# A change to a kernel

A Trainium2 kernel in raw Bass. Each change is traced through the code before it is run; then its result is given, and at the end why.

## The inputs

From the reference program:

~~~python
kernel_name = 'mk_conv_preact_d2_conv_nchw512_r4_bf2af3'
~~~

The reference program's inputs, by name, type and shape:

~~~text
x: float32 [8, 128, 16, 16]
L0_conv_sin: float32 [256, 16]
L0_conv_cos: float32 [256, 16]
L0_conv_w_qkvo: float32 [512, 128]
L0_conv_b_qkvo: float32 [512]
L0_conv_w_lepe: float32 [128, 1, 5, 5]
L0_conv_b_lepe: float32 [128]
L0_conv_w_proj: float32 [128, 128]
L0_conv_b_proj: float32 [128]
L1_conv_norm_w: float32 [128]
L1_conv_norm_b: float32 [128]
L1_conv_W_in: float32 [128, 32]
L1_conv_conv_w: float32 [64, 1, 4]
L1_conv_conv_b: float32 [64]
L1_conv_W_x: float32 [34, 64]
L1_conv_W_dt: float32 [64, 2]
L1_conv_b_dt: float32 [64]
L1_conv_A_log: float32 [64, 16]
L1_conv_D: float32 [64]
L1_conv_W_out: float32 [32, 64]
L1_conv_proj_w: float32 [128, 128]
L1_conv_proj_b: float32 [128]
L1_conv_skip_scale: float32 [1]
~~~

## The kernel

This version passes the check below. Parts that the changes do not touch are left out, as marked.

~~~python
from contextlib import ExitStack
import concourse.bass as bass
from concourse import mybir
F32 = mybir.dt.float32
BF16 = mybir.dt.bfloat16
ALU = mybir.AluOpType
ACT = mybir.ActivationFunctionType
AX_X = mybir.AxisListType.X
P = 128
B, C, H, W = 8, 128, 16, 16
T = H * W
HEADS, HD = 8, 16
Q, CM = 4, 32
DI, DS, DCONV, DTR = 64, 16, 4, 2
GROUPS, SG, DD = 8, 4, 32
# ... lines 16 to 19 left out
ROUNDS = len(PLACES)
# ... lines 21 to 36 left out
def block_kernel(nc, x, w0, w1, cc, out):
    with ExitStack() as ctx:
        def sb(name, shape, dt=F32):
            return ctx.enter_context(nc.sbuf_tensor(name, shape, dt))
        sems = {}
        def S(name):
            if name not in sems:
                sems[name] = ctx.enter_context(nc.semaphore(name))
            return sems[name]
        X = sb("X", [P, B, T])
# ... lines 47 to 50 left out
        wpatch = sb("wpatch", [P, Q * ROUNDS, CM])
        wtap, wtaps = sb("wtap", [P, DI]), sb("wtaps", [P, DCONV, DI])
        wdt = sb("wdt", [P, P])
        negA0, negA = sb("negA0", [P, GROUPS]), sb("negA", [P, GROUPS])
# ... lines 55 to 69 stand in the diff
        x1sq, gi, ga, nv, lnv, rs, ms = (sb(n, [P, w]) for n, w in (
            ("x1sq", T), ("gi", 2), ("ga", 2), ("nv", 1), ("lnv", 1), ("rs", 1), ("ms", 1)))
        xg, sq, lr, rr, xl = (sb(n, [P, T]) for n in ("xg", "sq", "lr", "rr", "xl"))
        XN = [sb(f"XN_{j}", [P, DCONV - 1 + T]) for j in range(2)]
        XN4 = sb("XN4", [P, Q, T])
        xk = [sb(f"xk_{j}", [P, T]) for j in range(2)]
        xs = [sb(f"xs_{j}", [P, 2, T]) for j in range(2)]
        zs = [sb(f"zs_{j}", [P, 2, T]) for j in range(2)]
# ... lines 78 to 82 left out
        Bs, Cs = ([sb(f"{n}_{k}", [P, 4 * T]) for k in range(SG)] for n in ("Bs", "Cs"))
        dec = [sb(f"dec_{j}", [P, 4, T]) for j in range(4)]
        hst = [sb(f"hst_{j}", [P, 4 * T]) for j in range(4)]
        y2 = sb("y2", [P, 2, T])
        sq2, lr2, rr2, xl2 = (sb(n, [P, T]) for n in ("sq2", "lr2", "rr2", "xl2"))
        F0, F1, F2, Y = (ctx.enter_context(nc.psum_tensor(n, [P, 512], F32)) for n in ("F0", "F1", "F2", "Y"))
        DB = ctx.enter_context(nc.psum_tensor("DB", [P, 4, 2 * T], F32))
        DU, BIN = DB[:, 0:2, :], DB[:, 2:4, :]
        def flat(ap):
            return ap.rearrange("p a t -> p (a t)")
        def wt(name, i=0, n=None, rows=P):
            for tile, table in ((W0s, W0), (W1s, W1), (CCs, CC)):
                if name in table:
                    a, w = table[name]
                    n = w if n is None else n
                    return tile[0:rows, a + i:a + i + n]
# ... lines 99 to 104 stand in the diff
        def segment(works, s):
            for work in works:
                while work[1] == s:
                    work[1] = work[2] + next(work[0], IDLE) * work[3] // 8
        def periods(eng, chains, start, unit, finish):
            weights, front, lepe, mid, tail, back, lead = chains
# ... lines 111 to 136 left out
            for left in (2, 1, 0):
                period(B - 1 - left, (B - 1 - left) % 2, ahead=left)
            finish()
            run([begin(back, B - 1, 1)], 0, SEGMENTS)
# ... lines 141 to 149 stand in the diff
        delta_dram = nc.dram_tensor("delta_scratch", [2, DI, 2, 2 * T], F32).ap()
        bc_dram = nc.dram_tensor("bc_scratch", [2, 2, DS, 2 * 2 * T], F32).ap()
# ... lines 152 to 155 left out
        def _(sp):
            sp.dma_start(X[:, 0:1, :], x_dram[:, 0:1, :]).then_inc(S("x0_loaded"), 16)
# ... lines 158 to 161 left out
            sp.dma_start(X[:, 1:, :], x_dram[:, 1:, :]).then_inc(S("x_loaded"), 16)
# ... lines 163 to 192 left out
            def load_bc(b, j, k):
# ... lines 194 to 197 left out
                for which, (copies, sem) in enumerate(((Bs[k], "b_copied"), (Cs[k], "c_copied"))):
                    rows = bc_dram[j, which, SG * k:SG * k + SG]
                    sp.dma_start(copies[:], rows.unsqueeze(0).broadcast_to([DD, SG, 4 * T])).then_inc(
                        S(f"{sem}_{k}"), 16)
            def load_delta(b, j, kg):
# ... lines 203 to 205 left out
                sp.dma_start(flat(dlt[2 * j + kg][:]), rows.unsqueeze(1).broadcast_to([DD, SG, 4 * T])).then_inc(
                    S(f"delta_copied_{kg}"), 16)
            def tail(b, j):
# ... lines 209 to 212 left out
                spill(b, j)
                yield 19
# ... lines 215 to 225 stand in the diff
                sp.wait_ge(S("delta_out"), 16 * 2)
                load_delta(b, j, 1)
                load_bc(b, j, 3)
            def back(b, j):
                yield 31
                sp.wait_ge(S("f2_read"), b + 2)
                sp.dma_start(out_dram[:, bass.ds(b, 1), :], X[:, bass.ds(b, 1), :]).then_inc(S("stored"), 16)
# ... lines 233 to 244 left out
            sp.wait_ge(S("stored"), 16 * B)
        @block.tensor
        def _(pe):
            mm = nc.tensor.matmul
            def setup():
                pe.wait_ge(S("group_loaded"), 16)
                averages(0, 0, 1, F0)
                pe.wait_ge(S("cc_loaded"), 16)
                pe.wait_ge(S("wqkvo_loaded"), 16)
            def averages(k, lo, hi, bank):
                pe.wait_ge(S("gin_ready"), k + 1)
# ... lines 256 to 264 stand in the diff
                mm(F2[:, 0:P], wt("wdt_in", rows=DTR), wt("wdt_out", rows=DTR), start=True, stop=True)
                mm(F2[:, P:P + 1], wt("pw"), wt("lnb"), start=True, stop=True)
                for kg in range(2):
                    last = mm(F2[:, T + P * kg:T + P * kg + P], wt("wout", P * kg, P), wt("center"),
                              start=True, stop=True)
                last.then_inc(S("wprod_done"), 1)
            def front(b, j):
                yield 1
                pe.wait_ge(S("xg0_ready"), b + 1)
                wait(pe, "kvm_ready", b)
                for i in range(2):
# ... lines 276 to 302 stand in the diff
                yield 28
                pe.wait_ge(S("kvT_ready"), b + 1)
                for blk in range(2):
                    last = mm(F0[:, 0:P], KVT[:, blk, :], KVT[:, 2 + blk, :], start=(blk == 0), stop=(blk == 1))
                last.then_inc(S("kv_done"), 1)
            def lepe(b, j):
                for n, (dy, dx) in enumerate(PLACES):
                    yield (24, 25, 26, 26, 28, 29, 29, 29)[n]
                    if n == 0:
                        pe.wait_ge(S("wpatch_ready"), 1)
                        pe.wait_ge(S("v_shifted"), 16 * len(SHIFTS) * (b + 1))
                        wait(pe, "xl_ready", b)
                    at = dy * WP + dx
                    for q in range(Q):
                        img = V4[:, q, at:at + H * WP].rearrange("p (h w) -> p h w", h=H)
                        last = mm(F1[CM * q:CM * q + CM, 0:T], wpatch[:, ROUNDS * q + n, :],
                                  img[:, :, 0:W],
                                  start=(n == 0), stop=(n == ROUNDS - 1))
                last.then_inc(S("lepe_done"), 1)
# ... lines 322 to 335 stand in the diff
                yield 20
                pe.wait_ge(S("sq_ready"), b + 1)
                mm(F1[:, T:2 * T], wt("mean"), sq[:], start=True, stop=True).then_inc(S("var_done"), 1)
            def quarters(half):
                return XN4[:].rearrange("p (a h) t -> p a h t", h=2)[:, :, half, :]
            def tail(b, j):
                yield 3
                pe.wait_ge(S("xn_shifted"), 16 * DCONV * b)
                wait(pe, "bc_ready", b)
                if isinstance(b, int) and b == 1:
                    pe.wait_ge(S("decay_ready"), SG)
                wait(pe, "f2_read", max(1, b - 1) if isinstance(b, int) else b - 1)
                for half in range(2):
                    last = mm(F2[DI * half:DI * half + DI, :], wtap[:], quarters(half), start=True, stop=True)
                last.then_inc(S("xp_done"), 1)
                yield 6
                pe.wait_ge(S("xs_ready"), b + 1)
                for kg in range(2):
                    for i in range(Q):
                        half, qq = divmod(i, 2)
                        last = mm(F2[CM * i:CM * i + CM, T * kg:T * kg + T], wt("wz", CM * kg, CM),
                                  XN4[:, 2 * qq + half, :], start=True, stop=True)
                last.then_inc(S("z_done"), 1)
                yield 8
                pe.wait_ge(S("zs_ready"), b + 1)
                mm(F2[:], wdt[:], flat(xs[j][:]), start=True, stop=True).then_inc(S("dt_done"), 1)
                yield 11
# ... lines 363 to 369 stand in the diff
                    for q in range(Q):
                        qq, half = divmod(q, 2)
                        last = mm(DB[DI * half:DI * half + DI, q, 0:T], wtaps[CM * q:CM * q + CM, k, :],
                                  XN[j][CM * q:CM * q + CM, k:k + T], start=(k == 0), stop=(k == DCONV - 1))
                last.then_inc(S("xp_done"), 1)
                for kg in range(2):
                    for i in range(Q):
                        half, qq = divmod(i, 2)
                        rows = slice(CM * (2 * qq + half), CM * (2 * qq + half) + CM)
# ... lines 379 to 411 stand in the diff
                for half in range(2):
                    p0 = DI * half + DD * kg
# ... lines 414 to 424 stand in the diff
                        half, qq = divmod(i, 2)
# ... lines 426 to 431 stand in the diff
            def start():
                broadcast_du(0, 0, 0)
            def unit(b, j, g, side, more):
                side()
                if g == SG - 1:
# ... lines 437 to 439 left out
                side()
                side()
                if g >= LAG:
                    collect(b, j, g - LAG)
                elif not isinstance(b, int) or b > 0:
# ... lines 445 to 450 stand in the diff
            periods(pe, (weights, front, lepe, mid, tail, back, lead), start, unit, finish)
        @block.scalar
        def _(act):
# ... lines 454 to 456 left out
            act.dma_start(W0s[:, w0_split:], w0[:, w0_split:]).then_inc(S("w0_loaded"), 16)
# ... lines 458 to 465 left out
            def deviations(k, lo, hi):
                act.wait_ge(S("gnv_ready"), k + 1)
                af(gln[:, lo:hi, :], gnv[:, lo:hi, :], ACT.Ln, bias=wt("eps"), scale=-1.0).then_inc(S("gln_ready"), 1)
                act.wait_ge(S("gln_ready"), k + 1)
                af(grs[:, lo:hi, :], gln[:, lo:hi, :], ACT.Exp, scale=-0.5).then_inc(S("grs_ready"), 1)
            def front(b, j):
                yield 0
                act.wait_ge(S("gms_ready"), 1 if isinstance(b, int) and b == 0 else 2)
                af(xg0[:].unsqueeze(1), X[:, bass.ds(b, 1), :], ACT.Identity, bias=gms[:, bass.ds(b, 1), :],
                   scale=grs[:, bass.ds(b, 1), :]).then_inc(S("xg0_ready"), 1)
# ... lines 476 to 484 stand in the diff
                yield 9
                act.wait_ge(S("vo_done"), b + 1)
                wait(act, "lepe_done", b)
                af(vpad[:, 0:WP * WP].rearrange("p (h w) -> p h w", h=WP)[:, PAD:PAD + H, PAD:PAD + W],
                   F0[:, 0:T].rearrange("p (h w) -> p h w", h=H),
                   ACT.Identity, bias=wt("bqkvo", 2, 1)).then_inc(S("vpad_ready"), 1)
                yield 9
                af(vS[:], F0[:, 0:T], ACT.Identity, bias=wt("bqkvo", 2, 1))
                yield 9
                wait(act, "u3_ready", b - 1)
# ... lines 495 to 507 stand in the diff
                af(zS[j][:], lz[:], ACT.Exp, scale=-1.0).then_inc(S("zS_ready"), 1)
                yield 27
                act.wait_ge(S("kvT_done"), b + 1)
                nc.scalar.copy(flat(KVT[:]), F0[:]).then_inc(S("kvT_ready"), 1)
# ... lines 512 to 522 stand in the diff
                yield 18
                act.wait_ge(S("lnv_ready"), b + 1)
                af(rs[:], lnv[:], ACT.Exp, scale=-0.5).then_inc(S("rs_ready"), 1)
                yield 18
                act.wait_ge(S("gms_ready"), 2)
                act.wait_ge(S("ms_ready"), b + 1)
                af(xg[:].unsqueeze(1), X[:, bass.ds(b, 1), :], ACT.Identity, bias=ms[:], scale=rs[:]).then_inc(
# ... lines 530 to 532 left out
                af(sq[:], F1[:, 0:T], ACT.Square).then_inc(S("sq_ready"), 1)
                yield 20
                act.wait_ge(S("var_done"), b + 1)
                af(lr[:], F1[:, T:2 * T], ACT.Ln, bias=wt("eps")).then_inc(S("lr_ready"), 1)
# ... lines 537 to 544 left out
            def tail(b, j):
# ... lines 546 to 561 left out
                af(F2[:], ab[:], ACT.Exp, scale=-1.0).then_inc(S("em_ready"), 1)
                yield 8
                act.wait_ge(S("em_ready"), b + 1)
                wait(act, "cor_ready", b)
                af(um1[:], F2[:], ACT.Identity, bias=1.0)
                yield 8
                wait(act, "dl1_ready", b)
                af(lnu[:], F2[:], ACT.Ln, bias=1.0).then_inc(S("lnu_ready"), 1)
                yield 11
                act.wait_ge(S("bc_done"), b + 1)
                wait(act, "bc_out", 16 * b)
                nc.scalar.copy(bc[:], F2[0:2 * 2 * DS, :]).then_inc(S("bc_ready"), 1)
                yield 19
# ... lines 575 to 581 stand in the diff
                    rows = slice(DI * half, DI * half + DI)
                    last = af(xs[j][rows], DB[rows, half::2, 0:T], ACT.Silu, bias=wt("convb")[rows])
                last.then_inc(S("xs_ready"), 1)
# ... lines 585 to 591 stand in the diff
                af(um1[:], ab[:], ACT.Exp, scale=-1.0).then_inc(S("em_ready"), 1)
# ... lines 593 to 599 stand in the diff
                yield 25
                act.wait_ge(S("xc2_done"), b + 1)
                af(sq2[:], F2[:, 0:T], ACT.Square).then_inc(S("sq2_ready"), 1)
                yield 31
                act.wait_ge(S("var2_done"), b + 1)
                af(lr2[:], F2[:, T:2 * T], ACT.Ln, bias=wt("eps")).then_inc(S("lr2_ready"), 1)
# ... lines 606 to 611 stand in the diff
                    for half, bank in enumerate((Y, F2)):
                        last = af(dec[g][:, 2 * half:2 * half + 2, 1:T],
                                  bank[:].rearrange("p (a t) -> p a t", a=2)[:, :, 1:T], ACT.Exp,
                                  scale=negA[:, g:g + 1])
                    last.then_inc(S("decay_ready"), 1)
                    return
                wait(act, "h_ready", GROUPS * b + g - 3)
                if g % SG == 0:
                    act.wait_ge(S(f"delta_copied_{g // SG}"), 16 * (b + g // SG))
                af(dec[g % 4][:, :, 1:T], dlt[2 * j + g // SG][:, :, 1:T], ACT.Exp, scale=negA[:, g:g + 1]).then_inc(
# ... lines 622 to 626 left out
            def unit(b, j, g, side, more):
                side()
                side()
                if g + LEAD < GROUPS:
                    if not isinstance(b, int) or b > 0 or g + LEAD >= SG:
                        decay(b, j, g + LEAD)
                elif more:
                    decay(b + 1, 1 - j, g + LEAD - GROUPS)
# ... lines 635 to 643 stand in the diff
            setup()
            periods(act, (weights, front, lepe, mid, tail, back, lead), start, unit, lambda: None)
        @block.gpsimd
        def _(pool):
            tt = nc.gpsimd.tensor_tensor
# ... lines 649 to 651 left out
            for tile in dec:
                nc.gpsimd.memset(tile[:, :, 0:1], 0.0).then_inc(S("borders_zero"), 1)
            pool.wait_ge(S("w0_loaded"), 16)
# ... lines 655 to 666 stand in the diff
                yield 12
                pool.wait_ge(S("u2_ready"), b + 1)
                pool.wait_ge(S("o_ready"), b + 1)
                tt(u3[:], u2[:], oS[j][:], ALU.mult).then_inc(S("u3_ready"), 1)
            def tail(b, j):
                yield 13
                pool.wait_ge(S("cor_ready"), b + 1)
                tt(dl1[:], lnu[:], cor[:], ALU.subtract).then_inc(S("dl1_ready"), 1)
                yield 13
                pool.wait_ge(S("dl1_ready"), b + 1)
                wait(pool, "delta_out", 16 * 2 * b)
                tt(delta[:], dl1[:], rl[:], ALU.add).then_inc(S("delta_ready"), 1)
                pool.wait_ge(S("delta_ready"), b + 1)
                wait(pool, "du_bc", 2 * (b - 1))
                tt(du[j][:], delta[:], flat(xs[j][:]), ALU.mult).then_inc(S("du_ready"), 1)
            def lead(b, j):
                yield from ()
            def back(b, j):
                yield from ()
            def unit(b, j, g, side, more):
# ... lines 687 to 696 stand in the diff
                yield from ()
            periods(pool, (weights, front, lepe, mid, tail, back, lead), lambda: None, unit, lambda: None)
        @block.vector
        def _(dve):
# ... lines 701 to 721 left out
            def variances(k, lo, hi, bank):
# ... lines 723 to 727 left out
                v.tensor_tensor(gsq[:, lo:hi, :], averages, averages, ALU.mult).then_inc(S("gsq_ready"), 1)
# ... lines 729 to 731 left out
            def offsets(k, lo, hi):
                dve.wait_ge(S("grs_ready"), k + 1)
                v.scalar_tensor_tensor(out=gms[:, lo:hi, :], in0=gavg[:, lo:hi, 0:1], scalar=-1.0,
                                       in1=grs[:, lo:hi, :], op0=ALU.mult, op1=ALU.mult).then_inc(S("gms_ready"), 1)
            def weights(b, j):
                yield 0
                dve.wait_ge(S("w0_loaded"), 16)
                dve.wait_ge(S("w1_loaded"), 32)
# ... lines 740 to 772 stand in the diff
                v.tensor_reduce(nmx[:], F0[:, 0:T], AX_X, ALU.max, negate=True).then_inc(S("nmx_ready"), 1)
                yield 19
                dve.wait_ge(S("exp_eff"), b + 1)
                v.reciprocal(rE[:], sumE[:]).then_inc(S("rE_ready"), 1)
# ... lines 777 to 789 stand in the diff
                v.tensor_tensor(KVM[j][:], F0[:, 0:P], wt("head"), ALU.mult).then_inc(S("kvm_ready"), 1)
            def lepe(b, j):
                yield from ()
            def mid(b, j):
                yield 11
                dve.wait_ge(S("res_done"), b + 1)
                dve.wait_ge(S("zS_ready"), b + 1)
                v.tensor_tensor(u1[:], F1[:, T:2 * T], zS[j][:], ALU.mult).then_inc(S("u1_ready"), 1)
                yield 11
                dve.wait_ge(S("lepe_done"), b + 1)
# ... lines 800 to 813 stand in the diff
                                       op0=ALU.mult, op1=ALU.subtract).then_inc(S("nv_ready"), 1)
                yield 18
                dve.wait_ge(S("rs_ready"), b + 1)
                wait(dve, "xg_ready", b)
                v.scalar_tensor_tensor(out=ms[:], in0=ga[:, 0:1], scalar=-1.0, in1=rs[:],
                                       op0=ALU.mult, op1=ALU.mult).then_inc(S("ms_ready"), 1)
                yield 22
                dve.wait_ge(S("rr_ready"), b + 1)
                v.scalar_tensor_tensor(out=xl[:], in0=F1[:, 0:T], scalar=wt("lnw"), in1=rr[:],
                                       op0=ALU.mult, op1=ALU.mult).then_inc(S("xl_ready"), 1)
            def tail(b, j):
                yield 12
                dve.wait_ge(S("lnu_ready"), b + 1)
                wait(dve, "dl1_ready", b)
# ... lines 828 to 837 stand in the diff
                v.tensor_tensor(cor[:], dl1[:], um1[:], ALU.subtract).then_inc(S("cor_ready"), 1)
# ... lines 839 to 843 left out
                v.tensor_tensor(delta[:], dl1[:], rl[:], ALU.add).then_inc(S("delta_ready"), 1)
                dve.wait_ge(S("delta_ready"), b + 1)
                v.tensor_tensor(du[j][:], delta[:], flat(xs[j][:]), ALU.mult).then_inc(S("du_ready"), 1)
# ... lines 847 to 877 stand in the diff
            periods(dve, (weights, front, lepe, mid, tail, back, lead), lambda: None, unit, lambda: None)
def kernel(**inputs):
    import numpy as np
# ... lines 881 to 894 left out
    for n, (py, px) in enumerate(PLACES):
        for k, (y, x) in enumerate(PATCH):
            tap = (py + y, px + x)
            if tap not in placed and 0 <= min(tap) and max(tap) < KS:
                placed.add(tap)
                wlepe[k, :, :, n] = a["L0_conv_w_lepe"][:, 0, tap[0], tap[1]].reshape(Q, CM).T
    wlepe = wlepe.reshape(P, Q * ROUNDS)
    w0 = pack(W0, W0_COLS, {
# ... lines 903 to 909 stand in the diff
    wz[DCONV - 1] = W_in[DI:].T
    for kg in range(2):
        for q in range(Q):
            i = 2 * (q % 2) + q // 2
            wout[CM * q:CM * q + CM, kg, CM * i:CM * i + CM] = W_out[:, CM * kg:CM * kg + CM]
    wbc = np.zeros((2, DI, 2, 2 * DS), f)
    for half in range(2):
# ... lines 917 to 919 left out
    w1 = pack(W1, W1_COLS, {
# ... lines 921 to 923 left out
        "convt": np.tile(a["L1_conv_conv_w"][:, 0, :].T.reshape(1, DCONV * DI), (P, 1)),
        "wzr": np.tile(W_in[DI:].T, (Q, 1)), "convb": col(both(a["L1_conv_conv_b"])),
# ... lines 926 to 931 left out
    ident = np.eye(P, dtype=f)
    head = (c[:, None] // HD == c[None] // HD).astype(f)
    rot = np.zeros((P, P), f)
# ... lines 935 to 955 left out
~~~

## The check

Each version is built for the chip and then run in the instruction-level simulator with its race detector on. The run must end, and the outputs must be finite and agree with the reference within bounds. A version can fail by a data race, a semaphore race, a deadlock, NaN or inf, wrong values, a read of memory that it has not written, or a refusal by the build. The simulator fills memory that was never written with NaN and refuses most reads of bytes that still belong to an earlier tile.

## Change 1, to the kernel above

~~~diff
--- before.py
+++ after.py
@@ -55,15 +55,15 @@
         bout = sb("bout", [P, 1])
         cwout = sb("cwout", [P, 2, P])
         dsel = sb("dsel", [P, 4, CM])
-        xg0, e_qk, r_qk = sb("xg0", [P, T]), sb("e_qk", [P, 2, T]), sb("r_qk", [P, 2, T])
+        xg0, r_qk = sb("xg0", [P, T]), sb("r_qk", [P, 2, T])
         QK, kraw = sb("QK", [P, 2, T]), sb("kraw", [P, T])
-        qsum, Mq, nmx, Ex, sumE, rE, ksum, Mk = (sb(n, [P, w]) for n, w in (
-            ("qsum", 1), ("Mq", P), ("nmx", 1), ("Ex", T), ("sumE", 1), ("rE", 1), ("ksum", 1), ("Mk", P)))
+        qsum, Mq, nmx, sumE, rE, ksum, Mk = (sb(n, [P, w]) for n, w in (
+            ("qsum", 1), ("Mq", P), ("nmx", 1), ("sumE", 1), ("rE", 1), ("ksum", 1), ("Mk", P)))
         vS, oS = sb("vS", [P, T]), [sb(f"oS_{j}", [P, T]) for j in range(2)]
         vpad = sb("vpad", [P, WP * WP + SHIFTS[-1]])
         V4 = sb("V4", [P, Q, WP * WP])
-        t1, t2 = sb("t1", [P, 2, T]), sb("t2", [P, 2, T])
-        QKR = [sb(f"QKR_{j}", [P, 2, T]) for j in range(2)]
+        tq, tk = sb("tq", [P, 2, T]), sb("tk", [P, 2, T])
+        QR = [sb(f"QR_{j}", [P, T]) for j in range(2)]
         lz, zS = sb("lz", [P, T]), [sb(f"zS_{j}", [P, T]) for j in range(2)]
         KVT, KVM = sb("KVT", [P, 4, P]), [sb(f"KVM_{j}", [P, P]) for j in range(2)]
         u1, u2, u3 = sb("u1", [P, T]), sb("u2", [P, T]), sb("u3", [P, T])
@@ -99,6 +99,10 @@
         def wait(eng, name, count):
             if not isinstance(count, int) or count > 0:
                 eng.wait_ge(S(name), count)
+        def halved(b):
+            return isinstance(b, int) and b >= B - HALVED
+        def halves(tile, half):
+            return tile[:, 2 * T * half:2 * T * half + 2 * T]
         def begin(chain, b, j, at=0, rate=8):
             steps = chain(b, j)
             return [steps, at + next(steps, IDLE) * rate // 8, at, rate]
@@ -141,9 +145,10 @@
         SIDES = 4
         SEGMENTS = SIDES * GROUPS
         IDLE = 100 * SEGMENTS
-        PROLOGUE = (((113, 8),), ((59, 4),), ((48, 3), (81, 8), (116, 6)), ((0, 12), (43, 7), (72, 13), (98, 14)), ((15, 6), (39, 11), (85, 7), (112, 10)), ((35, 6),))
-        START = 110
+        PROLOGUE = (((110, 8),), ((64, 8),), ((44, 8), (80, 8), (108, 8)), ((20, 8), (55, 8), (80, 8), (108, 8)), ((17, 8), (44, 8), (81, 8), (108, 8)), ((30, 8),))
+        START = 108
         LAG = 1
+        HALVED = 2
         LEAD = 2
         v_dram = nc.dram_tensor("v_scratch", [P, WP * WP + SHIFTS[-1]], F32).ap()
         xn_dram = nc.dram_tensor("xn_scratch", [P, DCONV - 1 + T], F32).ap()
@@ -215,11 +220,11 @@
                 load_delta(b, j, 0)
                 load_delta(b, j, 1)
             def lead(b, j):
-                yield 1
+                yield 12
                 sp.wait_ge(S("bc_ready"), b + 1)
                 sp.dma_start(bc_dram[j].rearrange("w s (h n) -> h (w s) n", h=2), bc[:]).then_inc(S("bc_out"), 16)
                 load_bc(b, j, 0)
-                yield 15
+                yield 14
                 spill(b, j)
                 load_bc(b, j, 1)
                 load_bc(b, j, 2)
@@ -256,9 +261,9 @@
                 mm(bank[:, 0:2 * (hi - lo)], wt("group"), gin[:, lo:hi, :].rearrange("p b s -> p (b s)"),
                    start=True, stop=True).then_inc(S("gavg_done"), 1)
             def weights(b, j):
-                yield 5
+                yield 2
                 averages(1, 1, B, F2)
-                yield 6
+                yield 2
                 pe.wait_ge(S("gavg_ready"), 2)
                 pe.wait_ge(S("w0_loaded"), 16)
                 pe.wait_ge(S("w1_loaded"), 32)
@@ -276,27 +281,31 @@
                     last = mm(F0[:, T * i:T * i + T], wt("wqkvo", C * i, C), xg0[:], start=True, stop=True)
                 last.then_inc(S("qk_done"), 1)
                 yield 9
-                pe.wait_ge(S("qk_act"), 2 * b + 2)
+                pe.wait_ge(S("q_ready"), b + 1)
+                pe.wait_ge(S("k_ready"), b + 1)
                 for i in range(2):
                     last = mm(F0[:, T * i:T * i + T], wt("wqkvo", C * (2 + i), C), xg0[:], start=True, stop=True)
                 last.then_inc(S("vo_done"), 1)
                 yield 12
-                pe.wait_ge(S("k_ready"), b + 1)
                 pe.wait_ge(S("mq_ready"), b + 1)
                 pe.wait_ge(S("o_ready"), b + 1)
                 mm(F0[:, 0:T], Mq[:], kraw[:], start=True, stop=True).then_inc(S("eff_done"), 1)
-                yield 19
-                pe.wait_ge(S("kk_ready"), b + 1)
-                mm(F0[:], wt("rot"), flat(QK[:]), start=True, stop=True).then_inc(S("rot_done"), 1)
                 yield 22
                 pe.wait_ge(S("mk_ready"), b + 1)
-                pe.wait_ge(S("t2_ready"), b + 1)
                 mm(F0[:, 0:T], Mk[:], QK[:, 0, :], start=True, stop=True).then_inc(S("den_done"), 1)
-                yield 23
-                pe.wait_ge(S("rope_ready"), b + 1)
+                yield 22
+                pe.wait_ge(S("tq_ready"), b + 1)
+                for which, turn in enumerate(("ident", "rot")):
+                    last = mm(F0[:, T:2 * T], wt(turn), tq[:, which, :], start=(which == 0), stop=(which == 1))
+                last.then_inc(S("rope_done"), 1)
+                yield 24
                 pe.wait_ge(S("lz_ready"), b + 1)
+                pe.wait_ge(S("qr_ready"), b + 1)
+                pe.wait_ge(S("tk_ready"), b + 1)
                 for blk in range(2):
-                    nc.tensor.transpose(F0[:, P * blk:P * blk + P], QKR[j][:, 1, P * blk:P * blk + P], wt("ident"))
+                    for which, turn in enumerate(("ident", "rot")):
+                        mm(F0[:, P * blk:P * blk + P], tk[:, which, P * blk:P * blk + P], wt(turn),
+                           start=(which == 0), stop=(which == 1))
                     last = nc.tensor.transpose(F0[:, 2 * P + P * blk:3 * P + P * blk], vS[:, P * blk:P * blk + P],
                                                wt("ident"))
                 last.then_inc(S("kvT_done"), 1)
@@ -322,14 +331,18 @@
             def mid(b, j):
                 yield 9
                 pe.wait_ge(S("kvm_ready"), b + 1)
-                pe.wait_ge(S("rope_ready"), b + 1)
-                mm(F1[:, T:2 * T], KVM[j][:], QKR[j][:, 0, :], start=True, stop=True).then_inc(S("res_done"), 1)
+                pe.wait_ge(S("qr_ready"), b + 1)
+                mm(F1[:, T:2 * T], KVM[j][:], QR[j][:], start=True, stop=True).then_inc(S("res_done"), 1)
                 yield 12
+                pe.wait_ge(S("gms_ready"), 2)
+                pe.wait_ge(S("u2_ready"), b + 1)
+                mm(F1[:, T:2 * T], wt("ident"), X[:, bass.ds(b, 1), :].rearrange("p b t -> p (b t)"), start=True,
+                   stop=False)
                 pe.wait_ge(S("u3_ready"), b + 1)
-                mm(F1[:, 0:T], wt("wproj"), u3[:], start=True, stop=True).then_inc(S("proj_done"), 1)
+                mm(F1[:, T:2 * T], wt("wproj"), u3[:], start=False, stop=True).then_inc(S("proj_done"), 1)
                 yield 17
                 pe.wait_ge(S("gi_ready"), b + 1)
-                mm(F1[:, T:T + 2], wt("groupsum"), gi[:], start=True, stop=True).then_inc(S("g2_done"), 1)
+                mm(F1[:, 0:2], wt("groupsum"), gi[:], start=True, stop=True).then_inc(S("g2_done"), 1)
                 yield 19
                 pe.wait_ge(S("xg_ready"), b + 1)
                 mm(F1[:, 0:T], wt("center"), xg[:], start=True, stop=True).then_inc(S("xc_done"), 1)
@@ -363,7 +376,7 @@
                 pe.wait_ge(S("cor_ready"), b + 1)
                 mm(F2[0:2 * 2 * DS, :], wt("wBC"), flat(xs[j][:]), start=True, stop=True).then_inc(S("bc_done"), 1)
             def lead(b, j):
-                yield 0
+                yield 3
                 pe.wait_ge(S("xn_ready"), b + 1)
                 pe.wait_ge(S("weights_ready"), 1)
                 for k in range(DCONV):
@@ -379,33 +392,45 @@
                         last = mm(Y[CM * i:CM * i + CM, T * kg:T * kg + T], wt("wzr", CM * kg, CM)[rows],
                                   XN[j][rows, DCONV - 1:], start=True, stop=True)
                 last.then_inc(S("z_done"), 1)
-                yield 7
+                yield 6
                 pe.wait_ge(S("f2_read"), 1)
                 pe.wait_ge(S("xs_ready"), b + 1)
                 mm(F2[:], wdt[:], flat(xs[j][:]), start=True, stop=True).then_inc(S("dt_done"), 1)
                 mm(BIN[0:2 * 2 * DS, 1, :], wt("wBC"), flat(xs[j][:]), start=True, stop=True).then_inc(S("bc_done"), 1)
-                yield 21
+                yield 11
                 pe.wait_ge(S("zs_ready"), b + 1)
                 pe.wait_ge(S("delta_ready"), b + 1)
                 for half, bank in enumerate((Y, F2)):
                     last = mm(bank[:], wt("pick")[DI * half:DI * half + DD], delta[DI * half:DI * half + DD, :],
                               start=True, stop=True)
                 last.then_inc(S("delta_bc"), 1)
-            def back(b, j):
-                yield 18
-                pe.wait_ge(S("y2_ready"), b + 1)
+            def skip(b, j):
                 pe.wait_ge(S("xk_ready"), b + 1)
                 pe.wait_ge(S("f2_read"), b + 1)
                 pe.wait_ge(S("bc_ready"), min(b + 3, B) if isinstance(b, int) else b + 3)
-                for kg in range(2):
-                    mm(F2[:, 0:T], cwout[:, kg, :], y2[:, kg, :], start=(kg == 0), stop=False)
-                mm(F2[:, 0:T], wt("center"), xk[j][:], start=False, stop=True).then_inc(S("xc2_done"), 1)
+                mm(F2[:, 0:T], wt("center"), xk[j][:], start=True, stop=False)
+            def back(b, j):
+                if isinstance(b, int) and b == B - 1:
+                    pe.wait_ge(S("y2_ready"), b + 1)
+                    mm(F2[:, 0:T], cwout[:, 1, :], y2[:, 1, :], start=False, stop=True).then_inc(S("xc2_done"), 1)
+                yield 18
+                if not (isinstance(b, int) and b == B - 1):
+                    skip(b, j)
+                    pe.wait_ge(S("y2_ready"), b + 1)
+                    for kg in range(2):
+                        last = mm(F2[:, 0:T], cwout[:, kg, :], y2[:, kg, :], start=False, stop=(kg == 1))
+                    last.then_inc(S("xc2_done"), 1)
                 yield 26
                 pe.wait_ge(S("sq2_ready"), b + 1)
                 mm(F2[:, T:2 * T], wt("mean"), sq2[:], start=True, stop=True).then_inc(S("var2_done"), 1)
                 yield 29
                 pe.wait_ge(S("xl2_ready"), b + 1)
-                mm(F2[:, 0:T], wt("pw"), xl2[:], start=True, stop=True).then_inc(S("proj2_done"), 1)
+                last_batch = isinstance(b, int) and b == B - 1
+                done = mm(F2[:, 0:T], wt("pw"), xl2[:], start=True, stop=last_batch)
+                if not last_batch:
+                    done = mm(F2[:, 0:T], wt("ident"), X[:, bass.ds(b, 1), :].rearrange("p b t -> p (b t)"),
+                              start=False, stop=True)
+                done.then_inc(S("proj2_done"), 1)
             def broadcast_du(b, j, kg):
                 pe.wait_ge(S("du_ready"), b + 1)
                 wait(pe, "b_ready", GROUPS * b + SG * kg)
@@ -414,11 +439,14 @@
                     last = mm(DU[:, half, :], wt("pick")[p0:p0 + DD], du[j][p0:p0 + DD, :], start=True, stop=True)
                 last.then_inc(S("du_bc"), 1)
             def collect(b, j, g):
-                pe.wait_ge(S("hc_ready"), GROUPS * b + g + 1)
+                u = GROUPS * b + g
+                pe.wait_ge(S("hc_ready"), u + 1 if not halved(b) else u)
                 if isinstance(b, int) and b == 0 and g == 0:
                     pe.wait_ge(S("decay_ready"), SG)
                 if g == 0:
                     wait(pe, "y2_ready", b)
+                if isinstance(b, int) and b == B - 1 and g == SG:
+                    pe.wait_ge(S("y2_half"), 1)
                 kg = g // 4
                 if g % 4 == 0:
                     for i in range(Q):
@@ -426,6 +454,13 @@
                         mm(Y[CM * i:CM * i + CM, T * kg:T * kg + T], dsel[:, 2 * half + kg, :], xs[j][:, qq, :],
                            start=True, stop=False)
                 for i in range(Q):
+                    if halved(b) and i == 0:
+                        pe.wait_ge(S("hc_half"), u - GROUPS * (B - HALVED) + 1)
+                    if halved(b) and i == Q // 2:
+                        if u == GROUPS * B - 1:
+                            pe.wait_ge(S("hc_last"), 1)
+                        else:
+                            pe.wait_ge(S("hc_ready"), u + 1)
                     last = mm(Y[CM * i:CM * i + CM, T * kg:T * kg + T], wt("place"),
                               hst[g % 4][:, T * i:T * i + T], start=False, stop=(g % 4 == 3))
                 last.then_inc(S("y_summed"), 1)
@@ -445,6 +480,9 @@
                     collect(b - 1, 1 - j, GROUPS + g - LAG)
                 side()
             def finish():
+                skip(B - 1, 1)
+                pe.wait_ge(S("y2_half"), 1)
+                mm(F2[:, 0:T], cwout[:, 0, :], y2[:, 0, :], start=False, stop=False)
                 for g in range(GROUPS - LAG, GROUPS):
                     collect(B - 1, 1, g)
             setup()
@@ -476,9 +514,12 @@
                 yield 2
                 act.wait_ge(S("qk_done"), b + 1)
                 for i in range(2):
-                    bias, src = wt("bqkvo", i, 1), F0[:, T * i:T * i + T]
-                    af(e_qk[:, i, :], src, ACT.Exp, bias=bias)
-                    af(r_qk[:, i, :], src, ACT.Relu, bias=bias).then_inc(S("qk_act"), 1)
+                    af(r_qk[:, i, :], F0[:, T * i:T * i + T], ACT.Relu, bias=wt("bqkvo", i, 1)).then_inc(
+                        S("qk_relu"), 1)
+                for i in range(2):
+                    act.wait_ge(S("qk_relu"), 2 * b + i + 1)
+                    src = F0[:, T * i:T * i + T]
+                    af(src, src, ACT.Exp, bias=wt("bqkvo", i, 1)).then_inc(S("qk_act"), 1)
                 yield 8
                 act.wait_ge(S("q_ready"), b + 1)
                 af(Mq[:], wt("headq"), ACT.Copy, scale=qsum[:]).then_inc(S("mq_ready"), 1)
@@ -495,13 +536,15 @@
                 af(oS[j][:], F0[:, T:2 * T], ACT.Identity, bias=wt("bqkvo", 3, 1)).then_inc(S("o_ready"), 1)
                 yield 16
                 act.wait_ge(S("nmx_ready"), b + 1)
-                af(Ex[:], F0[:, 0:T], ACT.Exp, bias=nmx[:], accum_out=sumE[:]).then_inc(S("exp_eff"), 1)
+                af(F0[:, T:2 * T], F0[:, 0:T], ACT.Exp, bias=nmx[:], accum_out=sumE[:]).then_inc(S("exp_eff"), 1)
                 yield 18
                 act.wait_ge(S("kk_ready"), b + 1)
                 af(Mk[:], wt("head"), ACT.Copy, scale=ksum[:]).then_inc(S("mk_ready"), 1)
                 yield 20
-                act.wait_ge(S("den_done"), b + 1)
+                act.wait_ge(S("rope_done"), b + 1)
                 wait(act, "u1_ready", b - 1)
+                wait(act, "res_done", b - 1)
+                nc.scalar.copy(QR[j][:], F0[:, T:2 * T]).then_inc(S("qr_ready"), 1)
                 af(lz[:], F0[:, 0:T], ACT.Ln, bias=wt("zeps")).then_inc(S("lz_ready"), 1)
                 yield 27
                 act.wait_ge(S("lz_ready"), b + 1)
@@ -512,11 +555,13 @@
             def lepe(b, j):
                 yield from ()
             def mid(b, j):
-                yield 12
+                yield 13
+                act.wait_ge(S("proj_done"), b + 1)
+                wait(act, "g2_done", b)
+                af(x1sq[:], F1[:, T:2 * T], ACT.Square, bias=wt("bproj"), accum_out=gi[:, 1:2])
                 act.wait_ge(S("gms_ready"), 2)
-                act.wait_ge(S("x1_ready"), b + 1)
-                af(x1sq[:].unsqueeze(1), X[:, bass.ds(b, 1), :], ACT.Square, accum_out=gi[:, 1:2]).then_inc(
-                    S("gi_ready"), 1)
+                af(X[:, bass.ds(b, 1), :], F1[:, T:2 * T].unsqueeze(1), ACT.Identity, bias=wt("bproj"),
+                   accum_out=gi[:, 0:1]).then_inc(S("gi_ready"), 1)
                 yield 18
                 act.wait_ge(S("nv_ready"), b + 1)
                 af(lnv[:], nv[:], ACT.Ln, bias=wt("eps"), scale=-1.0).then_inc(S("lnv_ready"), 1)
@@ -575,7 +620,7 @@
                 wait(act, "xc2_done", b - 1)
                 af(xk[j][:], XN[j][:, DCONV - 1:], ACT.Copy, scale=wt("skip")).then_inc(S("xk_ready"), 1)
             def lead(b, j):
-                yield 0
+                yield 5
                 nc.scalar.preload_act_table_set("silu_and_others")
                 act.wait_ge(S("xp_done"), b + 1)
                 for half in range(2):
@@ -585,7 +630,7 @@
                 act.wait_ge(S("z_done"), b + 1)
                 af(flat(zs[j][:]), Y[:], ACT.Silu).then_inc(S("zs_ready"), 1)
                 nc.scalar.preload_act_table_set("natural_log_exp_and_others")
-                yield 15
+                yield 7
                 act.wait_ge(S("dt_done"), b + 1)
                 af(ab[:], F2[:], ACT.Abs, bias=wt("bdt")).then_inc(S("abs_ready"), 1)
                 act.wait_ge(S("abs_ready"), b + 1)
@@ -593,7 +638,7 @@
                 act.wait_ge(S("em_ready"), b + 1)
                 af(lnu[:], um1[:], ACT.Ln, bias=1.0).then_inc(S("lnu_ready"), 1)
                 af(rl[:], F2[:], ACT.Relu, bias=wt("bdt")).then_inc(S("rl_ready"), 1)
-                yield 16
+                yield 19
                 wait(act, "xc2_done", b - 1)
                 af(xk[j][:], XN[j][:, DCONV - 1:], ACT.Copy, scale=wt("skip")).then_inc(S("xk_ready"), 1)
             def back(b, j):
@@ -606,6 +651,13 @@
                 yield 31
                 act.wait_ge(S("lr2_ready"), b + 1)
                 af(rr2[:], lr2[:], ACT.Exp, scale=-0.5).then_inc(S("rr2_ready"), 1)
+                yield 31
+                if isinstance(b, int) and b == B - 1:
+                    return
+                act.wait_ge(S("gms_ready"), 2)
+                act.wait_ge(S("proj2_done"), b + 1)
+                af(X[:, bass.ds(b, 1), :], F2[:, 0:T].unsqueeze(1), ACT.Identity, bias=bout[:]).then_inc(
+                    S("f2_read"), 1)
             def decay(b, j, g):
                 if isinstance(b, int) and b == 0 and g < SG:
                     act.wait_ge(S("delta_bc"), 1)
@@ -635,9 +687,9 @@
                 side()
                 side()
             def weights(b, j):
-                yield 0
+                yield 4
                 deviations(1, 1, B)
-                yield 14
+                yield 13
                 act.wait_ge(S("w0_loaded"), 16)
                 act.wait_ge(S("w1_loaded"), 32)
                 af(negA0[:], wt("alog"), ACT.Exp).then_inc(S("expA"), 1)
@@ -655,12 +707,11 @@
             def front(b, j):
                 yield 18
                 pool.wait_ge(S("kk_ready"), b + 1)
-                tt(t1[:], QK[:], wt("cos").unsqueeze(1).broadcast_to([P, 2, T]), ALU.mult).then_inc(S("t1_ready"), 1)
-                yield 21
-                pool.wait_ge(S("t1_ready"), b + 1)
-                pool.wait_ge(S("t2_ready"), b + 1)
-                wait(pool, "res_done", b - 1)
-                tt(QKR[j][:], t1[:], t2[:], ALU.add).then_inc(S("rope_ready"), 1)
+                wait(pool, "kvT_done", b)
+                turns = wt("cos", 0, 2 * T).rearrange("p (a t) -> p a t", a=2)
+                tt(tq[:], QK[:, 0:1, :].broadcast_to([P, 2, T]), turns, ALU.mult).then_inc(S("tq_ready"), 1)
+                yield 19
+                tt(tk[:], QK[:, 1:2, :].broadcast_to([P, 2, T]), turns, ALU.mult).then_inc(S("tk_ready"), 1)
             def lepe(b, j):
                 yield from ()
             def mid(b, j):
@@ -687,10 +738,18 @@
                 side()
                 side()
                 u = GROUPS * b + g
-                pool.wait_ge(S("h_ready"), u + 1)
                 if g < SG:
                     pool.wait_ge(S(f"c_copied_{g}"), 16 * (b + 1))
-                tt(hst[g % 4][:], hst[g % 4][:], Cs[g % SG][:], ALU.mult).then_inc(S("hc_ready"), 1)
+                if halved(b):
+                    for half, (done, signal) in enumerate((("h_half", "hc_half"), ("h_ready", "hc_ready"))):
+                        if half == 1 and u == GROUPS * B - 1:
+                            break
+                        pool.wait_ge(S(done), u + 1 - (1 - half) * GROUPS * (B - HALVED))
+                        part = halves(hst[g % 4], half)
+                        tt(part, part, halves(Cs[g % SG], half), ALU.mult).then_inc(S(signal), 1)
+                else:
+                    pool.wait_ge(S("h_ready"), u + 1)
+                    tt(hst[g % 4][:], hst[g % 4][:], Cs[g % SG][:], ALU.mult).then_inc(S("hc_ready"), 1)
                 side()
                 side()
             def weights(b, j):
@@ -740,33 +799,33 @@
                 v.tensor_tensor(wpatch[:], wt("ident32").unsqueeze(1).broadcast_to([P, Q * ROUNDS, CM]),
                                 wt("wlepe").unsqueeze(2).broadcast_to([P, Q * ROUNDS, CM]), ALU.mult).then_inc(
                                     S("wpatch_ready"), 1)
-                yield 1
+                yield 0
                 moments(1, 1, B)
-                yield 6
+                yield 5
                 variances(1, 1, B, F2)
-                yield 7
+                yield 8
                 offsets(1, 1, B)
-                yield 8
+                yield 9
                 v.tensor_tensor(wtap[:], wt("wxp"), wt("convw"), ALU.mult)
                 v.tensor_tensor(wtaps[:], wt("convt").rearrange("p (k d) -> p k d", k=DCONV),
                                 wt("wxp").unsqueeze(1).broadcast_to([P, DCONV, DI]), ALU.mult)
                 v.tensor_scalar(dsel[:].rearrange("p a m -> p (a m)"), wt("ident"), wt("D"), None, ALU.mult).then_inc(
                     S("weights_ready"), 1)
-                yield 9
+                yield 10
                 dve.wait_ge(S("wprod_done"), 1)
                 v.tensor_tensor(wdt[:], F2[:, 0:P], wt("half"), ALU.mult)
                 v.tensor_copy(flat(cwout[:]), F2[:, T:2 * T])
                 v.tensor_tensor(bout[:], F2[:, P:P + 1], wt("pb"), ALU.add).then_inc(S("f2_read"), 1)
-                yield 22
+                yield 11
                 dve.wait_ge(S("expA"), 1)
                 v.tensor_scalar(negA[:], negA0[:], -1.0, None, ALU.mult).then_inc(S("negA_ready"), 1)
             def front(b, j):
                 yield 5
                 dve.wait_ge(S("qk_act"), 2 * b + 2)
-                v.scalar_tensor_tensor(out=QK[:, 0, :], in0=e_qk[:, 0, :], scalar=1.0, in1=r_qk[:, 0, :],
+                v.scalar_tensor_tensor(out=QK[:, 0, :], in0=F0[:, 0:T], scalar=1.0, in1=r_qk[:, 0, :],
                                        op0=ALU.min, op1=ALU.add, accum_out=qsum[:]).then_inc(S("q_ready"), 1)
                 yield 5
-                v.scalar_tensor_tensor(out=kraw[:], in0=e_qk[:, 1, :], scalar=1.0, in1=r_qk[:, 1, :],
+                v.scalar_tensor_tensor(out=kraw[:], in0=F0[:, T:2 * T], scalar=1.0, in1=r_qk[:, 1, :],
                                        op0=ALU.min, op1=ALU.add).then_inc(S("k_ready"), 1)
                 yield 14
                 dve.wait_ge(S("eff_done"), b + 1)
@@ -777,13 +836,8 @@
                 yield 19
                 dve.wait_ge(S("rE_ready"), b + 1)
                 dve.wait_ge(S("k_ready"), b + 1)
-                v.scalar_tensor_tensor(out=QK[:, 1, :], in0=Ex[:], scalar=rE[:], in1=kraw[:],
+                v.scalar_tensor_tensor(out=QK[:, 1, :], in0=F0[:, T:2 * T], scalar=rE[:], in1=kraw[:],
                                        op0=ALU.mult, op1=ALU.mult, accum_out=ksum[:]).then_inc(S("kk_ready"), 1)
-                yield 21
-                dve.wait_ge(S("w0_loaded"), 16)
-                dve.wait_ge(S("rot_done"), b + 1)
-                v.tensor_tensor(t2[:], F0[:].rearrange("p (a t) -> p a t", a=2),
-                                wt("sin").unsqueeze(1).broadcast_to([P, 2, T]), ALU.mult).then_inc(S("t2_ready"), 1)
                 yield 29
                 dve.wait_ge(S("kv_done"), b + 1)
                 wait(dve, "res_done", b - 1)
@@ -800,14 +854,9 @@
                 dve.wait_ge(S("u1_ready"), b + 1)
                 v.scalar_tensor_tensor(out=u2[:], in0=F1[:, 0:T], scalar=wt("blepe"), in1=u1[:],
                                        op0=ALU.add, op1=ALU.add).then_inc(S("u2_ready"), 1)
-                yield 14
-                dve.wait_ge(S("proj_done"), b + 1)
-                xb = X[:, bass.ds(b, 1), :]
-                v.scalar_tensor_tensor(out=xb, in0=F1[:, 0:T].unsqueeze(1), scalar=wt("bproj"), in1=xb,
-                                       op0=ALU.add, op1=ALU.add, accum_out=gi[:, 0:1]).then_inc(S("x1_ready"), 1)
-                yield 16
+                yield 17
                 dve.wait_ge(S("g2_done"), b + 1)
-                v.tensor_copy(ga[:], F1[:, T:T + 2]).then_inc(S("ga_ready"), 1)
+                v.tensor_copy(ga[:], F1[:, 0:2]).then_inc(S("ga_ready"), 1)
                 yield 17
                 dve.wait_ge(S("ga_ready"), b + 1)
                 v.scalar_tensor_tensor(out=nv[:], in0=ga[:, 0:1], scalar=ga[:, 0:1], in1=ga[:, 1:2],
@@ -828,10 +877,10 @@
                 v.scalar_tensor_tensor(out=cor[:], in0=um1[:], scalar=1.0, in1=F2[:],
                                        op0=ALU.subtract, op1=ALU.subtract).then_inc(S("cor_ready"), 1)
             def lead(b, j):
-                yield 6
+                yield 11
                 dve.wait_ge(S("bc_done"), b + 1)
                 v.tensor_copy(bc[:], BIN[0:2 * 2 * DS, 1, :]).then_inc(S("bc_ready"), 1)
-                yield 16
+                yield 12
                 dve.wait_ge(S("em_ready"), b + 1)
                 v.tensor_scalar(dl1[:], um1[:], 1.0, -1.0, ALU.add, ALU.add).then_inc(S("u_ready"), 1)
                 dve.wait_ge(S("u_ready"), b + 1)
@@ -847,31 +896,64 @@
             def back(b, j):
                 yield 4
                 dve.wait_ge(S("y_summed"), GROUPS * (b + 1))
-                v.tensor_tensor(flat(y2[:]), Y[:], flat(zs[j][:]), ALU.mult).then_inc(S("y2_ready"), 1)
+                if isinstance(b, int) and b == B - 1:
+                    v.tensor_tensor(y2[:, 1, :], Y[:, T:2 * T], zs[j][:, 1, :], ALU.mult).then_inc(S("y2_ready"), 1)
+                else:
+                    v.tensor_tensor(flat(y2[:]), Y[:], flat(zs[j][:]), ALU.mult).then_inc(S("y2_ready"), 1)
                 yield 29
                 dve.wait_ge(S("rr2_ready"), b + 1)
                 v.scalar_tensor_tensor(out=xl2[:], in0=F2[:, 0:T], scalar=wt("lnw"), in1=rr2[:],
                                        op0=ALU.mult, op1=ALU.mult).then_inc(S("xl2_ready"), 1)
                 yield 30
+                if not (isinstance(b, int) and b == B - 1):
+                    return
                 dve.wait_ge(S("proj2_done"), b + 1)
                 xb = X[:, bass.ds(b, 1), :]
                 v.scalar_tensor_tensor(out=xb, in0=F2[:, 0:T].unsqueeze(1), scalar=bout[:], in1=xb,
                                        op0=ALU.add, op1=ALU.add).then_inc(S("f2_read"), 1)
             def unit(b, j, g, side, more):
                 u = GROUPS * b + g
+                first = GROUPS * (B - HALVED)
                 if g % SG == 0:
                     dve.wait_ge(S("du_bc"), 2 * b + g // SG + 1)
                 if g < SG:
                     dve.wait_ge(S(f"b_copied_{g}"), 16 * (b + 1))
-                wait(dve, "h_ready", u)
-                v.tensor_tensor(flat(BIN), flat(DU), Bs[g % SG][:], ALU.mult).then_inc(S("b_ready"), 1)
-                side()
-                side()
-                dve.wait_ge(S("b_ready"), u + 1)
-                dve.wait_ge(S("decay_ready"), u + 1)
-                wait(dve, "y_summed", u - 3)
-                v.tensor_tensor_scan(hst[g % 4][:], flat(dec[g % 4][:]), flat(BIN), 0.0,
-                                     ALU.mult, ALU.add).then_inc(S("h_ready"), 1)
+                if halved(b):
+                    for half, (done, signal) in enumerate((("h_half", "b_half"), ("h_ready", "b_ready"))):
+                        if half == 1 or u == first:
+                            dve.wait_ge(S("h_ready"), u)
+                        else:
+                            dve.wait_ge(S("h_half"), u - first)
+                        v.tensor_tensor(BIN[:, half, :], DU[:, half, :], halves(Bs[g % SG], half), ALU.mult).then_inc(
+                            S(signal), 1)
+                else:
+                    wait(dve, "h_ready", u)
+                    v.tensor_tensor(flat(BIN), flat(DU), Bs[g % SG][:], ALU.mult).then_inc(S("b_ready"), 1)
+                side()
+                if isinstance(b, int) and b == B - 1 and g == SG + 1:
+                    dve.wait_ge(S("y_summed"), GROUPS * b + SG)
+                    dve.wait_ge(S("xc2_done"), b)
+                    v.tensor_tensor(y2[:, 0, :], Y[:, 0:T], zs[j][:, 0, :], ALU.mult).then_inc(S("y2_half"), 1)
+                side()
+                if halved(b):
+                    dve.wait_ge(S("b_half"), u - first + 1)
+                    dve.wait_ge(S("decay_ready"), u + 1)
+                    dve.wait_ge(S("y_summed"), u - 3)
+                    v.tensor_tensor_scan(halves(hst[g % 4], 0), flat(dec[g % 4][:, 0:2, :]), BIN[:, 0, :], 0.0,
+                                         ALU.mult, ALU.add).then_inc(S("h_half"), 1)
+                    dve.wait_ge(S("b_ready"), u + 1)
+                    v.tensor_tensor_scan(halves(hst[g % 4], 1), flat(dec[g % 4][:, 2:4, :]), BIN[:, 1, :], 0.0,
+                                         ALU.mult, ALU.add).then_inc(S("h_ready"), 1)
+                    if u == GROUPS * B - 1:
+                        dve.wait_ge(S("h_ready"), u + 1)
+                        part = halves(hst[g % 4], 1)
+                        v.tensor_tensor(part, part, halves(Cs[g % SG], 1), ALU.mult).then_inc(S("hc_last"), 1)
+                else:
+                    dve.wait_ge(S("b_ready"), u + 1)
+                    dve.wait_ge(S("decay_ready"), u + 1)
+                    wait(dve, "y_summed", u - 3)
+                    v.tensor_tensor_scan(hst[g % 4][:], flat(dec[g % 4][:]), flat(BIN), 0.0,
+                                         ALU.mult, ALU.add).then_inc(S("h_ready"), 1)
                 side()
                 side()
             setup()
@@ -903,7 +985,7 @@
         "wqkvo": a["L0_conv_w_qkvo"].T, "bqkvo": a["L0_conv_b_qkvo"].reshape(4, C).T,
         "wlepe": wlepe, "blepe": col(a["L0_conv_b_lepe"]),
         "wproj": a["L0_conv_w_proj"].T, "bproj": col(a["L0_conv_b_proj"]),
-        "cos": np.tile(a["L0_conv_cos"].T, (HEADS, 1)), "sin": np.tile(a["L0_conv_sin"].T, (HEADS, 1))})
+        "cos": np.tile(a["L0_conv_cos"].T, (HEADS, 1)), "sin": np.tile(a["L0_conv_sin"].T.reshape(HD // 2, 2, T)[:, ::-1].reshape(HD, T), (HEADS, 1))})
     W_in, W_x, W_out = a["L1_conv_W_in"], a["L1_conv_W_x"], a["L1_conv_W_out"]
     wout = np.zeros((P, 2, P), f)
     wz = np.zeros((DCONV, CM, DI), f)
~~~

### Trace

1. Hunks in order.
 - Buffers: `e_qk`, `Ex`, `t1`, `t2`, `QKR` go; `tq`, `tk`, `QR` come.
 - Helpers `halved`, `halves`; `PROLOGUE`, `START`, `HALVED = 2`.
 - SP `lead` yields move.
 - PE: `weights` yields; `front` (rope as matmuls into F0); `mid` (residual added in F1); `lead` yields; `skip`/`back`; `collect`; `finish`.
 - ACT: in-place Exp in F0, `QR` copy, `mid` statistics and X write, `back` X write with `f2_read`, yields.
 - Pool: `tq`/`tk`; halved C products.
 - DVE: yields, F0 operands, removed `t2` and `x1`, split `y2`, halved products and scans.
 - Host: `sin` rows swapped in pairs.

2. SBUF space. Removed per partition: e_qk 2 KiB, Ex 1 KiB, and QKR shrinks from 4 KiB to 2 KiB; tq/tk equal t1/t2. The total shrinks, so no sum is needed.

3. Front, Q and K. ACT issues two Relus of F0 into `r_qk`, then waits `qk_relu >= 2*b + i + 1` and runs `af(src, src, ACT.Exp...)`. At b=0 the waits are 1 and 2. Does DVE read before both are done? It waits `qk_act` at 2b+2. Does PE overwrite F0 early? The v/o matmuls now wait `q_ready` and `k_ready` at b+1, both signalled by the DVE reads. Each DVE instruction has one PSUM input (F0) and one SBUF input (`r_qk`), which is legal.

4. Softmax output in PSUM. `af(F0[:, T:2 * T], F0[:, 0:T], ACT.Exp, ...)` overwrites o; ACT itself read o into `oS[j]`, and the eff matmul waited `o_ready`. DVE `kk` follows `rE_ready`, which follows `exp_eff`. PE `den` waits `mk_ready`, which ACT issues after `kk_ready`, so Ex has been consumed when F0 is next written. The dropped `k_ready` wait was already made by the same queue at yield 9.

5. Rope. Pool waits `kk_ready` at b+1 and `kvT_done` at b, then writes tq and tk. PE: `den` on columns 0:T, then ident and rot on T:2T with start, then no start. The start clears the whole bank's bits, but `den` is a finished single matmul. ACT waits `rope_done` (after `den` in PE order) before copying QR and reading `den` for lz. PE waits `lz_ready`, `qr_ready`, `tk_ready` before the K matmuls; each start/accumulate pair is adjacent, so no other group's start falls inside. QK of batch b+1 is rewritten only after `qk_done`, whose matmul waited `kvm_ready` for b, which lies behind `kvT_done` and so behind `tk_ready`.

6. Is the algebra the same? Formerly the sum over k of rot[k,p]·q[k], times sin[p]; now sin'[k] goes inside. With pairs (2i, 2i+1), sin'[k] must be sin of the partner, and the host's `[:, ::-1]` over pairs provides that. The `rot` construction is left out, as is W0's column layout; `wt("cos", 0, 2 * T)` needs sin to follow cos, which is the order in the pack call. No printed line contradicts either.

7. QR reuse. ACT waits `res_done` at b-1, so batches through b-2 have read that slot; two slots suffice. It already waited `u1_ready` at b-1, which is later than that res, so no new cycle arises.

8. Mid. PE waits `gms_ready` 2 and `u2_ready`, puts ident·X in F1[:,T:2T] with start, then accumulates wproj after `u3_ready`, with no yield between. u1 and u2 have both been read. ACT squares F1 plus bproj, then writes X; `gi` columns are guarded by `g2_done` at b. PE's X read precedes `proj_done`. The g2 result moves to F1[:,0:2], free since u2; DVE reads it, then `xg_ready` leads to the next write there. The X load is behind `gms_ready`. The printed `x1_ready` increment and wait are both removed.

9. Halved scans, units 48 to 63. At u=48 both product halves wait `h_ready` 48. At u=49 half 0 waits `h_half` 1 and half 1 `h_ready` 49, matching increments of one per unit. Scan half 0 waits `b_half` 1, `decay_ready` 49, `y_summed` 45 at u=48; hst slot u-4 is then free. Pool half 0 waits `h_half` 1, half 1 `h_ready` 49. PE collects i=0,1 after `hc_half` 1 and i=2,3 after `hc_ready` 49. At u=63 `hc_ready` stops at 63; collect first waits 63, then `hc_half` 16, then `hc_last` 1. All counts are met.

10. DVE at u=63 reads Cs[3] without `c_copied_3`. Is it ordered? It waited `y_summed` 60, so collect 59 has run, which needed pool's product at u=59, issued after the `c_copied_3` wait at 128. Closed. `halved` is false for a register b, and the last three periods use integers 5, 6, 7.

11. Split y2. At b=7, g=5 DVE waits `y_summed` 60 (collect 7,3, issued by PE in unit 4) and `xc2_done` 7 (back(6), PE segment 18, before 20). PE's collect(7,4) waits `y2_half`, so Y is not written while it is read. DVE's waits before `y2_half` need only PE unit 4 work; no cycle.

12. Last back. `finish` issues skip (start, F2[:,0:T]), waits `y2_half`, adds cwout 0, then collect(7,7) in Y, another bank. `begin(back, B - 1, 1)` is evaluated after `finish()`, so the code before its first yield adds cwout 1 after `y2_ready` 8. skip waited `f2_read` 8, which back(6) raises from ACT. DVE raises 1 and 9, ACT 2 to 8, each behind its own `proj2_done`; the increments are ordered and SP's wait b+2 matches.

13. Back of earlier batches. ident·X accumulates right after pw; X was written before `gi_ready`, which PE waited on. ACT reads F2, raises `f2_read`; tail waits `f2_read` b-1. ACT's rr2 precedes its `proj2_done` wait, so DVE's xl2 and PE's pw can proceed.

14. Yields as a deadlock source. In `weights`, PE waits `gavg_ready` 2 at segment 2 for DVE segment 5; DVE's front step at 5 needs PE front 1, earlier. DVE negA at 11 waits ACT at 13; ACT before that needs `offsets`-free work and DVE step 5. PE lead at 11 waits DVE lead at 12, whose inputs come from PE 6 and ACT 7. The use of `PROLOGUE` is left out, so the overlap with other chains cannot be traced fully.

15. Weighing: no fault is found. The remaining risk is a queue-order cycle in the prologue, or the unseen rot layout. The riskiest new access is DVE's read of Y beside collect(7,4), closed by `pe.wait_ge(S("y2_half"), 1)`. The forecast is a pass.

Verdict before the run: it passes the check (chance of passing: 83 in 100).

### Result

The version passed the check.

## Why change 1 passed

A near version failed with a semaphore race:

~~~text
SemaphoreRace: DVE (I-3291) increments semaphore 125:hc_ready from 63 to 64 and is not ordered after PE (I-1453)'s wait for it >= 62, which can be met by Pool (I-2516) (incremented it to 62) and also by this update: on hardware the wait may pass after either.
~~~

From that version to this one:

~~~diff
--- before.py
+++ after.py
@@ -339,5 +339,4 @@
                 mm(F1[:, T:2 * T], wt("ident"), X[:, bass.ds(b, 1), :].rearrange("p b t -> p (b t)"), start=True,
                    stop=False)
-                yield 12
                 pe.wait_ge(S("u3_ready"), b + 1)
                 mm(F1[:, T:2 * T], wt("wproj"), u3[:], start=False, stop=True).then_inc(S("proj_done"), 1)
@@ -459,5 +458,8 @@
                         pe.wait_ge(S("hc_half"), u - GROUPS * (B - HALVED) + 1)
                     if halved(b) and i == Q // 2:
-                        pe.wait_ge(S("hc_ready"), u + 1)
+                        if u == GROUPS * B - 1:
+                            pe.wait_ge(S("hc_last"), 1)
+                        else:
+                            pe.wait_ge(S("hc_ready"), u + 1)
                     last = mm(Y[CM * i:CM * i + CM, T * kg:T * kg + T], wt("place"),
                               hst[g % 4][:, T * i:T * i + T], start=False, stop=(g % 4 == 3))
@@ -946,5 +948,5 @@
                         dve.wait_ge(S("h_ready"), u + 1)
                         part = halves(hst[g % 4], 1)
-                        v.tensor_tensor(part, part, halves(Cs[g % SG], 1), ALU.mult).then_inc(S("hc_ready"), 1)
+                        v.tensor_tensor(part, part, halves(Cs[g % SG], 1), ALU.mult).then_inc(S("hc_last"), 1)
                 else:
                     dve.wait_ge(S("b_ready"), u + 1)
~~~

The easiest place to break is the last half product, u = 63, which moves from Pool to DVE: Pool hits `break`, and DVE multiplies by `halves(Cs[g % SG], 1)`. In the near version DVE signalled this on `hc_ready`, which Pool also increments.

Before that increment DVE waits `y_summed` at u - 3 = 60, so it is ordered after collect 59. The waits for Pool's products of units 60 to 62 lie beyond that point. The message shows the effect: DVE's update "from 63 to 64" is not ordered after PE's wait for >= 62. That wait could be met by Pool's 62nd increment, or by 61 from Pool plus DVE's one. In the second case PE could read an `hst` half that is not yet multiplied.

The rule comes from the message: a wait must not be satisfiable by an increment of another engine that is ordered neither after the wait nor after the increments that the wait counted.

This version signals on `hc_last`, and collect chooses `pe.wait_ge(S("hc_last"), 1)` when `u == GROUPS * B - 1`. Pool is then the sole incrementer of `hc_ready`: 48 whole units plus 15 second halves gives 63. PE's largest wait is 63, made by the second-half wait of collect at u = 62 and by the first wait of collect at u = 63. `hc_last` has one increment and one wait.

On a chip. No chip run of this version is shown, and a pass in the simulator leaves that open.

The trace in hindsight. The outcome was right, but the step nearest the danger was thinner than it needed to be. Step 9 counts correctly that "`hc_ready` stops at 63" and that `hc_last` is 1. It closes on "All counts are met", although counts were met in the near version too; what decides is that Pool alone now increments `hc_ready`.

Step 12 is false in "each behind its own `proj2_done`": the first `f2_read` increment stands behind `wprod_done`; increments 2 to 9 stand behind `proj2_done`.

Step 6 rested on the left-out `rot` and W0 layout, and step 14 on left-out `PROLOGUE` use. The pass settles both doubts for the simulator.

To carry over. When the last unit of a counted stream moves to another engine, check who increments the shared semaphore as well as its total: an increment ordered neither after an earlier wait nor after the increments which that wait counted can satisfy it, and a separate semaphore removes that.
